# A change to a kernel

A Trainium2 kernel in raw Bass. Each change is traced through the code before it is run; then its result is given, and at the end why.

## The inputs

From the reference program:

~~~python
kernel_name = 'mk_adj_ffn_d1_adj_r2_58df77'
~~~

The reference program's inputs, by name, type and shape:

~~~text
x: float32 [3327, 256]
adj: float32 [3327, 3327]
L0_gnn_W: float32 [4, 64, 64]
L0_gnn_V: float32 [4, 2, 64, 1]
L0_gnn_enc_bn_gamma: float32 [256]
L0_gnn_enc_bn_beta: float32 [256]
L0_gnn_enc_mlp_W: float32 [256, 256]
L0_gnn_enc_mlp_b: float32 [256]
L0_gnn_enc_mlp_bn_gamma: float32 [256]
L0_gnn_enc_mlp_bn_beta: float32 [256]
L0_gnn_dec_mlp_W: float32 [256, 256]
L0_gnn_dec_mlp_b: float32 [256]
L0_gnn_dec_mlp_bn_gamma: float32 [256]
L0_gnn_dec_mlp_bn_beta: float32 [256]
L0_ffn_Wg: float32 [256, 8]
L0_ffn_bg: float32 [8]
L0_ffn_W1: float32 [8, 256, 1024]
L0_ffn_b1: float32 [8, 1024]
L0_ffn_W2: float32 [8, 1024, 256]
L0_ffn_b2: float32 [8, 256]
~~~

## The kernel

This version passes the check below. Parts that the changes do not touch are left out, as marked.

~~~python
from contextlib import ExitStack
import concourse.bass as bass
from concourse import mybir
F32 = mybir.dt.float32
U8 = mybir.dt.uint8
U32 = mybir.dt.uint32
ALU = mybir.AluOpType
ACT = mybir.ActivationFunctionType
P = 128
N = 3327
T = -(-N // P)
NP = T * P
F = 256
KT = F // P
H = 4
D = F // H
HALF = NP // 2
NB = 4
BLK = HALF // NB
BLOCKS = 2 * NB
PASSES = 4
E = 8
FF = 1024
FT = FF // P
TB = 2
FB = T // TB
LN_EPS = 1e-5
BN_EPS = 1e-6
TINY = 1e-30
AHEAD = 2
def build(nc, x, adj_t, w, wt, v, enc_g, enc_b, emw_t, emb, em_g, em_b, dmw_t, dmb, dm_g, dm_b,
          wg, bg, w1, b1, w2, b2, out):
    xw_dram = nc.dram_tensor("xw_scratch", [NP, F], F32, kind="Internal").ap()
    f1_dram = nc.dram_tensor("f1_scratch", [H, NP], F32, kind="Internal").ap()
    inv_dram = nc.dram_tensor("inv_scratch", [2 * PASSES, 2, HALF], F32, kind="Internal").ap()
    with ExitStack() as ctx:
        def sb(name, shape, dt=F32, scope=ctx):
            return scope.enter_context(nc.sbuf_tensor(name, shape, dt))
        def sem(name):
            return ctx.enter_context(nc.semaphore(name))
        ident = sb("ident", [P, P])
# ... lines 42 to 48 left out
        ENC_G, ENC_B, EMB, EM_G, EM_B, DMB, DM_G, DM_B = range(8)
        bg_sb = sb("bg_sb", [P, E])
        wg_sb = sb("wg_sb", [P, KT, E])
        b1_sb = sb("b1_sb", [P, E, FT])
# ... lines 53 to 58 left out
        bnmv = sb("bnmv", [P, KT, 2])
        bnsc = sb("bnsc", [P, KT, 4])
        den = sb("den", [P, 2 * HALF // P])
        eiota = sb("eiota", [P, E], U32)
        eidx = sb("eidx", [P, E])
        comb_t = sb("comb_t", [E, P * 2])
        buf_s = sb("buf_s", [P, 2, NP])
        buf_p = sb("buf_p", [P, 2, NP])
        buf_e = sb("buf_e", [P, 2, NP])
        xc = sb("xc", [P, KT, NP])
        stage = sb("stage", [P, 2, 3 * D])
        with ExitStack() as attn:
            mask = sb("mask", [P, T, HALF], U8, attn)
            f1b = sb("f1b", [P, 2, 2, HALF], F32, attn)
            raw = sb("raw", [P, 2, HALF], F32, attn)
            invb = sb("invb", [P, HALF], F32, attn)
        x1 = sb("x1", [P, T, F])
        w1_sb = sb("w1_sb", [P, 2, KT, FF])
        w2_sb = sb("w2_sb", [P, 2, FT, F])
        h_sb = sb("h_sb", [P, FT, TB * P])
        logits = sb("logits", [P, T, E])
        top = sb("top", [P, T, 8])
        topi = sb("topi", [P, T, 8], U32)
        topf = sb("topf", [P, T, 2])
        gate = sb("gate", [P, T, 4])
        hot = sb("hot", [P, 2, T, E])
        comb = sb("comb", [P, T, E])
        ps = ctx.enter_context(nc.psum_tensor("ps", [P, 8, 512], F32))
        x_loaded = [sem(f"x_loaded{i}") for i in range(2)]
        consts_loaded = sem("consts_loaded")
        zeroed = sem("zeroed")
        ident_made = sem("ident_made")
        wv_made = sem("wv_made")
        wv_copied = sem("wv_copied")
        dve_step = sem("dve_step")
# ... lines 94 to 123 left out
        h_done = sem("h_done")
# ... lines 125 to 130 left out
        x1_done = sem("x1_done")
        ln2_done = sem("ln2_done")
        tr2_done = sem("tr2_done")
        tr2_copied = sem("tr2_copied")
        lg_done = sem("lg_done")
        gate_exp = sem("gate_exp")
        gate_in = sem("gate_in")
        comb_done = sem("comb_done")
        ct_done = sem("ct_done")
        ct_copied = sem("ct_copied")
        b2_done = sem("b2_done")
        b2_added = sem("b2_added")
        w_loaded = [sem(f"w_loaded{i}") for i in range(2)]
        up_done = sem("up_done")
        relu_done = sem("relu_done")
        down_done = sem("down_done")
        y_added = sem("y_added")
        out_stored = sem("out_stored")
        NCONST = 0
        xtm = buf_s[:, :, :].rearrange("p a n -> p (a n)").rearrange("p (t f) -> p t f", f=F)
        ptm = buf_p[:, :, :].rearrange("p a n -> p (a n)").rearrange("p (t f) -> p t f", f=F)
        f1row = raw[0:H, :, :].rearrange("p a n -> p (a n)")
# ... lines 153 to 169 left out
        ALL_CONSTS = 16 * len(consts)
        STEPS = T * PASSES
        UNITS = KT * BLOCKS
        block = ctx.enter_context(nc.Block())
        @block.sync
        def _(sp):
            for i in range(2):
                sp.dma_start(xtm[:, i * T0:(i + 1) * T0, :], x_tm[:, i * T0:(i + 1) * T0, :]).then_inc(x_loaded[i], 16)
            sp.wait_ge(zeroed, 3)
            with nc.allow_non_contiguous_dma(reason="small vectors"):
                for dst, src in consts:
                    sp.dma_start(dst, src).then_inc(consts_loaded, 16)
            sp.wait_ge(xw_copied, T)
            sp.dma_start(xw_dram.rearrange("(t p) f -> p t f", p=P), ptm).then_inc(xw_stored, 16)
            sp.wait_ge(f1_copied, BLOCKS)
            sp.dma_start(f1_dram, f1row).then_inc(f1_stored, 16)
            def load_f1(gp):
                half, pair = gp % PASSES // 2, gp % 2
                if gp >= 2:
                    sp.wait_ge(tanh_done, 2 * T * (gp - 1))
                src = f1_dram[2 * pair:2 * pair + 2, half * HALF:(half + 1) * HALF]
                sp.dma_start(f1b[:, gp % 2, :, :], src.rearrange("(a h) n -> a h n", a=1).to_broadcast([P, 2, HALF])) \
                    .then_inc(f1b_loaded[gp % 2], 16)
            sp.wait_ge(f1_stored, 16)
            load_f1(0)
            sp.wait_ge(xw_stored, 16)
            for gp in range(2 * PASSES):
                pair = gp % 2
                if gp + 1 < 2 * PASSES:
                    load_f1(gp + 1)
                if gp == PASSES:
                    sp.wait_ge(emb_stored, 16)
                with sp.Fori(0, T // 2) as t:
                    for s in range(2):
                        sp.wait_ge(e_free, gp * T + t * 2 + s + 1)
                        sp.dma_start(
                            stage[:, s, :].rearrange("p (c d) -> p c d", d=D)[:, 0:3:2, :],
                            xw_dram[bass.ds(t * (2 * P) + s * P, P), pair * P:(pair + 1) * P]
                            .rearrange("p (c d) -> p c d", d=D)).then_inc(stage_loaded[s], 16)
                if gp == PASSES - 1:
                    sp.wait_ge(et_copied, T // 2)
                    sp.dma_start(xw_dram.rearrange("(t p) f -> p t f", p=P), xtm).then_inc(emb_stored, 16)
            sp.wait_ge(masked, 2 * STEPS + AHEAD)
            sp.wait_ge(xc_ready, 4 * PASSES)
            sp.dma_start(x1[:, :, :], x_tm).then_inc(res_loaded, 16)
            def load_expert(e, s):
                sp.dma_start(w1_sb[:, s, :, :], w1[bass.ds(e, 1)].rearrange("a (t p) f -> p (a t) f", p=P)).then_inc(w_loaded[s], 16)
                sp.dma_start(w2_sb[:, s, :, :], w2[bass.ds(e, 1)].rearrange("a (t p) f -> p (a t) f", p=P)).then_inc(w_loaded[s], 16)
            load_expert(0, 0)
            load_expert(1, 1)
            with sp.Fori(1, E // 2) as e2:
                for s in range(2):
                    sp.wait_ge(down_done, e2 * (2 * FB) + ((s - 1) * FB + 1))
                    load_expert(e2 * 2 + s, s)
            sp.wait_ge(y_added, E * FB + 1)
            sp.dma_start(out[0:(T - 1) * P, :].rearrange("(t p) f -> p t f", p=P), x1[:, 0:T - 1, :]).then_inc(out_stored, 16)
            sp.dma_start(out[(T - 1) * P:N, :], x1[0:N - (T - 1) * P, T - 1, :]).then_inc(out_stored, 16)
            sp.wait_ge(out_stored, 32)
        @block.gpsimd
        def _(pool):
            nc.gpsimd.memset(w_bd[:, :, :], 0.0).then_inc(zeroed, 1)
            nc.gpsimd.memset(wt_bd[:, :, :], 0.0).then_inc(zeroed, 1)
            nc.gpsimd.memset(v_bd[:, :, :], 0.0).then_inc(zeroed, 1)
            nc.gpsimd.memset(ident[:, :], 0.0).then_inc(zeroed, 1)
            nc.gpsimd.memset(stage[:, :, :], 1.0).then_inc(zeroed, 1)
            nc.gpsimd.iota(eiota[:, :], [[1, E]], base=0, channel_multiplier=0).then_inc(zeroed, 1)
            pool.wait_ge(zeroed, 6)
            nc.gpsimd.tensor_copy(eidx[:, :], eiota[:, :]).then_inc(ident_made, 1)
            nc.gpsimd.affine_select(out=ident[:, :], in_=ident[:, :], compare_op=ALU.not_equal, fill=1.0,
                                    base=0, pattern=[[-1, P]], channel_multiplier=1).then_inc(ident_made, 1)
            def load_masks(count, half, after):
                def load_pair(t):
                    for s in range(2):
                        if after is not None:
                            pool.wait_ge(masked, t * 2 + (after + s + 1 + AHEAD))
                        if count or not isinstance(t, int):
                            pool.wait_ge(mask_loaded[s], (t + count * (T // 2)) * 16)
                        pool.dma_start(mask[:, bass.ds(t * 2 + s, 1), :].rearrange("p a n -> p (a n)"),
                                       adj_t[bass.ds(t * (2 * P) + s * P, P), half * HALF:(half + 1) * HALF]) \
                            .then_inc(mask_loaded[s], 16)
                load_pair(0)
                with pool.Fori(1, T // 2) as t:
                    load_pair(t)
            def spread_inverse(gp):
                pool.wait_ge(raw_copied, 2 * NB * (gp + 1))
                for h in range(2):
                    row = D * (1 - h)
                    pool.dma_start(den[:, h * (HALF // P):(h + 1) * (HALF // P)],
                                   raw[row:row + 1, h, :]).then_inc(den_moved, 16)
                pool.wait_ge(inv_ready, gp + 1)
                for h in range(2):
                    pool.dma_start(inv_dram[gp, h].rearrange("(p c) -> p c", p=P),
                                   den[:, h * (HALF // P):(h + 1) * (HALF // P)]).then_inc(inv_stored, 16)
                pool.wait_ge(inv_stored, 32 * (gp + 1))
                for h in range(2):
                    pool.dma_start(invb[h * D:(h + 1) * D, :],
                                   inv_dram[gp, h:h + 1].to_broadcast([D, HALF])).then_inc(inv_spread, 16)
            load_masks(0, 0, None)
            for gp in range(2 * PASSES):
                if gp:
                    spread_inverse(gp - 1)
                if gp % 2 and gp + 1 < 2 * PASSES:
                    load_masks((gp + 1) // 2, (gp // 2 + 1) % 2, gp * T)
            spread_inverse(2 * PASSES - 1)
        @block.scalar
        def _(act):
            act.sem_inc(exp_done, 1)
            act.wait_ge(var_ready, 1)
            nc.scalar.activation(rstd[:, :], rstd[:, :], ACT.Sqrt).then_inc(std_ready, 1)
            def copy_transposed(t, done, copied, dst):
                act.wait_ge(done, t + 1)
                nc.scalar.activation(dst[:, :, t * P:(t + 1) * P],
                                     ps[:, t % 4, 0:F].rearrange("p (k n) -> p k n", k=KT), ACT.Copy).then_inc(copied, 1)
            for t in range(T):
                copy_transposed(t, tr_done, tr_copied, buf_e)
# ... lines 285 to 287 left out
            def tanh(gp, jt, s):
                act.wait_ge(exp_done, jt + gp * T if gp or not isinstance(jt, int) else max(jt, 1))
                for h in range(2):
                    col = jt * H + (gp % 2) * 2 + h
                    nc.scalar.activation(buf_s[:, s, h * HALF:(h + 1) * HALF], f1b[:, gp % 2, h, :], ACT.Tanh,
                                         bias=f2h[:, bass.ds(col, 1)], scale=0.5).then_inc(tanh_done, 1)
            def exp(step, s):
                act.wait_ge(tanh_done, step * 2 + 2)
                act.wait_ge(masked, step + 1)
                nc.scalar.activation(buf_p[:, s, :], buf_s[:, s, :], ACT.Exp, scale=0.5).then_inc(exp_done, 1)
# ... lines 298 to 311 left out
            def bn_sqrt(n):
                act.wait_ge(var_ready, n + 1)
                nc.scalar.activation(bnsc[:, :, 0], bnsc[:, :, 0], ACT.Sqrt).then_inc(std_ready, 1)
# ... lines 315 to 337 left out
            bn_sqrt(3)
            act.wait_ge(var_ready, 5)
            nc.scalar.activation(rstd[:, :], rstd[:, :], ACT.Sqrt).then_inc(std_ready, 1)
            for t in range(T):
                copy_transposed(t, tr2_done, tr2_copied, buf_e)
            act.wait_ge(gate_in, 1)
            nc.scalar.activation(gate[:, :, 1], gate[:, :, 0], ACT.Exp).then_inc(gate_exp, 1)
            with act.Fori(0, E) as e:
                with act.Fori(0, FB) as n:
                    for f in range(FT):
                        act.wait_ge(up_done, e * (FB * FT) + n * FT + (f // 2 * 2 + 2))
                        if f == 0:
                            act.wait_ge(down_done, e * FB + n + 1)
                        nc.scalar.activation(h_sb[:, f, :], ps[:, f // 2, (f % 2) * 256:(f % 2) * 256 + 256], ACT.Relu,
                                             bias=b1_sb[:, bass.ds(e, 1), f:f + 1].rearrange("p a b -> p (a b)")).then_inc(relu_done, 1)
        @block.vector
        def _(dve):
            steps = [0]
            def link(ins):
                steps[0] += 1
                ins.then_inc(dve_step, 1)
                dve.wait_ge(dve_step, steps[0])
            dve.sem_inc(masked, AHEAD)
            dve.sem_inc(y_added, 1)
            dve.wait_ge(consts_loaded, ALL_CONSTS)
            dve.wait_ge(ident_made, 2)
            def layer_norm(src, dst, n, done, loaded):
                for t in range(T):
                    if loaded is not None and t % T0 == 0:
                        dve.wait_ge(loaded[t // T0], 16)
                    last = nc.vector.bn_stats(stats[:, t, :], src[:, t, :])
                link(last)
                for t in range(T):
                    last = nc.vector.bn_aggr(mv[:, t, :], stats[:, t, :])
                link(last)
                nc.vector.tensor_scalar(rstd[:, :], mv[:, :, 1], LN_EPS, None, ALU.add).then_inc(var_ready, 1)
                dve.wait_ge(std_ready, n)
                link(nc.vector.reciprocal(rstd[:, :], rstd[:, :]))
                for t in range(T):
                    nc.vector.tensor_scalar(dst[:, t, :], src[:, t, :], mv[:, t, 0:1], rstd[:, t:t + 1],
                                            ALU.subtract, ALU.mult).then_inc(done, 1)
# ... lines 379 to 385 left out
            def mask_steps(gp, t0, t1):
                with dve.Fori(t0, t1) as t:
                    for s in range(2):
# ... lines 389 to 392 left out
                        nc.vector.tensor_tensor(
                            buf_e[:, s, :].rearrange("p (h n) -> p h n", h=2),
                            buf_p[:, s, :].rearrange("p (h n) -> p h n", h=2),
                            mask[:, bass.ds(t * 2 + s, 1), :].to_broadcast([P, 2, HALF]),
                            ALU.mult).then_inc(masked, 1)
            def invert(gp):
                dve.wait_ge(den_moved, 32 * (gp + 1))
                link(nc.vector.tensor_scalar(den[:, :], den[:, :], TINY, None, ALU.max))
                nc.vector.reciprocal(den[:, :], den[:, :]).then_inc(inv_ready, 1)
            def normalise(gp):
                dve.wait_ge(inv_spread, 32 * (gp + 1))
                half, pair = gp % PASSES // 2, gp % 2
                for h in range(2):
                    q = slice(h * D, (h + 1) * D)
                    nc.vector.tensor_tensor(xc[q, pair, half * HALF:(half + 1) * HALF], raw[q, h, :], invb[q, :],
                                            ALU.mult).then_inc(xc_ready, 1)
            def attention(a):
                for q in range(PASSES):
# ... lines 411 to 480 left out
            nc.vector.tensor_copy(topf[:, :, :], topi[:, :, 0:2])
            nc.vector.tensor_tensor(gate[:, :, 0], top[:, :, 1], top[:, :, 0], ALU.subtract).then_inc(gate_in, 1)
            dve.wait_ge(gate_exp, 1)
            link(nc.vector.tensor_scalar(gate[:, :, 2], gate[:, :, 1], 1.0, None, ALU.add))
            link(nc.vector.reciprocal(gate[:, :, 2], gate[:, :, 2]))
            link(nc.vector.tensor_tensor(gate[:, :, 3], gate[:, :, 2], gate[:, :, 1], ALU.mult))
            for k in range(2):
                link(nc.vector.tensor_tensor(hot[:, k, :, :], eidx[:, :].rearrange("p (a e) -> p a e", a=1).to_broadcast([P, T, E]),
                                             topf[:, :, k:k + 1].to_broadcast([P, T, E]), ALU.is_equal))
                link(nc.vector.tensor_tensor(hot[:, k, :, :], hot[:, k, :, :], gate[:, :, 2 + k:3 + k].to_broadcast([P, T, E]), ALU.mult))
            link(nc.vector.tensor_tensor(comb[:, :, :], hot[:, 0, :, :], hot[:, 1, :, :], ALU.add))
            dve.sem_inc(comb_done, 1)
            for t in range(T):
                dve.wait_ge(ct_done, t + 1)
                nc.vector.tensor_copy(comb_t[:, (t % 2) * P:(t % 2 + 1) * P], ps[0:E, 4 + t % 2, 0:P]).then_inc(ct_copied, 1)
                dve.wait_ge(b2_done, t + 1)
                nc.vector.tensor_tensor(x1[:, t, :], x1[:, t, :], ps[:, 6, 0:F], ALU.add).then_inc(b2_added, 1)
            dve.wait_ge(b2_added, T)
            with dve.Fori(0, E) as e:
                with dve.Fori(0, FB) as n:
                    dve.wait_ge(down_done, e * FB + n + 2)
                    for i in range(TB):
                        row = x1[:, bass.ds(n * TB + i, 1), :].rearrange("p a f -> p (a f)")
                        last = nc.vector.scalar_tensor_tensor(
                            row, ps[:, 4 + i, 0:F],
                            comb[:, bass.ds(n * TB + i, 1), bass.ds(e, 1)].rearrange("p a f -> p (a f)"), row, ALU.mult, ALU.add)
                    last.then_inc(y_added, 1)
        @block.tensor
        def _(pe):
            pe.sem_inc(e_free, AHEAD)
            pe.sem_inc(down_done, 1)
            pe.wait_ge(ident_made, 2)
            pe.wait_ge(consts_loaded, ALL_CONSTS)
            for k in range(KT):
                last = nc.tensor.matmul(ps[:, 7, k * 2 * H:(k + 1) * 2 * H], wt_bd[:, k, :], v_bd[:, k, :], start=True, stop=True)
            last.then_inc(wv_made, 1)
            def transposes(src, ready, done, copied):
                for t in range(T):
                    pe.wait_ge(ready, t + 1)
# ... lines 520 to 607 left out
            for t in range(T):
                if t >= 8:
                    pe.wait_ge(x1_done, t - 7)
                for k in range(KT):
                    last = nc.tensor.transpose(ps[:, t % 8, k * P:(k + 1) * P], xc[:, k, t * P:(t + 1) * P], ident[:, :])
                last.then_inc(ot_done, 1)
            pe.wait_ge(x1_done, T)
            transposes(ptm, ln2_done, tr2_done, tr2_copied)
            pe.wait_ge(tr2_copied, T)
            for t in range(T):
                for k in range(KT):
                    last = nc.tensor.matmul(ps[:, 7, t * E:(t + 1) * E], buf_e[:, k, t * P:(t + 1) * P], wg_sb[:, k, :],
                                            start=(k == 0), stop=(k == KT - 1))
            last.then_inc(lg_done, 1)
            pe.wait_ge(comb_done, 1)
            for t in range(T):
                if t >= 2:
                    pe.wait_ge(ct_copied, t - 1)
                nc.tensor.transpose(ps[0:E, 4 + t % 2, 0:P], comb[:, t, :], ident[:, :]).then_inc(ct_done, 1)
                pe.wait_ge(ct_copied, t + 1)
                if t:
                    pe.wait_ge(b2_added, t)
                nc.tensor.matmul(ps[:, 6, 0:F], comb_t[:, (t % 2) * P:(t % 2 + 1) * P], b2_sb[:, :], start=True, stop=True).then_inc(b2_done, 1)
            pe.wait_ge(b2_added, T)
            with pe.Fori(0, E // 2) as e2:
                for s in range(2):
                    with pe.Fori(0, FB) as n:
                        pe.wait_ge(w_loaded[s], (e2 + 1) * 32)
                        for f in range(FT):
                            for k in range(KT):
                                mm = nc.tensor.matmul(ps[:, f // 2, (f % 2) * 256:(f % 2) * 256 + 256], w1_sb[:, s, k, f * P:(f + 1) * P],
                                                      buf_e[:, k, bass.ds(n * (TB * P), TB * P)], start=(k == 0), stop=(k == KT - 1))
                            mm.then_inc(up_done, 1)
                        pe.wait_ge(relu_done, e2 * (2 * FB * FT) + n * FT + (s * FB * FT + FT))
                        pe.wait_ge(y_added, e2 * (2 * FB) + n + (s * FB + 1))
                        for i in range(TB):
                            for f in range(FT):
                                mm = nc.tensor.matmul(ps[:, 4 + i, 0:F], h_sb[:, f, i * P:(i + 1) * P], w2_sb[:, s, f, :],
                                                      start=(f == 0), stop=(f == FT - 1))
                        mm.then_inc(down_done, 1)
_OUT = ("out_dram", (N, F))
def kernel(x, adj, L0_gnn_W, L0_gnn_V, L0_gnn_enc_bn_gamma, L0_gnn_enc_bn_beta, L0_gnn_enc_mlp_W, L0_gnn_enc_mlp_b,
           L0_gnn_enc_mlp_bn_gamma, L0_gnn_enc_mlp_bn_beta, L0_gnn_dec_mlp_W, L0_gnn_dec_mlp_b,
# ... lines 651 to 671 left out
    for name, a in host.items():
        a = np.ascontiguousarray(np.asarray(a))
        arrays[f"in_{name}"] = a
        args[name] = nc.dram_tensor(f"in_{name}", a.shape, mybir.dt.from_np(a.dtype), kind="ExternalInput").ap()
    out = nc.dram_tensor(_OUT[0], _OUT[1], F32, kind="ExternalOutput").ap()
# ... lines 677 to 680 left out
~~~

## The check

Each version is built for the chip and then run in the instruction-level simulator with its race detector on. The run must end, and the outputs must be finite and agree with the reference within bounds. A version can fail by a data race, a semaphore race, a deadlock, NaN or inf, wrong values, a read of memory that it has not written, or a refusal by the build. The simulator fills memory that was never written with NaN and refuses most reads of bytes that still belong to an earlier tile.

## Change 1, to the kernel above

~~~diff
--- before.py
+++ after.py
@@ -4,6 +4,8 @@
 F32 = mybir.dt.float32
 U8 = mybir.dt.uint8
 U32 = mybir.dt.uint32
+I32 = mybir.dt.int32
+F16 = mybir.dt.float16
 ALU = mybir.AluOpType
 ACT = mybir.ActivationFunctionType
 P = 128
@@ -22,8 +24,14 @@
 E = 8
 FF = 1024
 FT = FF // P
-TB = 2
-FB = T // TB
+PAIRS = 2 * T
+S = PAIRS + E
+GRAN = 512
+WG = KT * FF // GRAN
+W_SCALE = 64.0
+X_SCALE = 4.0
+H_SCALE = W_SCALE * X_SCALE
+Y_SCALE = H_SCALE * W_SCALE
 LN_EPS = 1e-5
 BN_EPS = 1e-6
 TINY = 1e-30
@@ -32,6 +40,8 @@
           wg, bg, w1, b1, w2, b2, out):
     xw_dram = nc.dram_tensor("xw_scratch", [NP, F], F32, kind="Internal").ap()
     f1_dram = nc.dram_tensor("f1_scratch", [H, NP], F32, kind="Internal").ap()
+    xs_dram = nc.dram_tensor("expert_input_scratch", [S * P, F], F32, kind="Internal").ap()
+    ys_dram = nc.dram_tensor("expert_output_scratch", [S * P, F], F32, kind="Internal").ap()
     inv_dram = nc.dram_tensor("inv_scratch", [2 * PASSES, 2, HALF], F32, kind="Internal").ap()
     with ExitStack() as ctx:
         def sb(name, shape, dt=F32, scope=ctx):
@@ -59,30 +69,46 @@
         bnmv = sb("bnmv", [P, KT, 2])
         bnsc = sb("bnsc", [P, KT, 4])
         den = sb("den", [P, 2 * HALF // P])
-        eiota = sb("eiota", [P, E], U32)
-        eidx = sb("eidx", [P, E])
-        comb_t = sb("comb_t", [E, P * 2])
-        buf_s = sb("buf_s", [P, 2, NP])
+        b1s = sb("b1s", [P, E, FT])
+        stage = sb("stage", [P, 2, 3 * D])
+        with ExitStack() as later:
+            x1 = sb("x1", [P, T, F], F32, later)
+            w1p = sb("w1p", [P, E * WG + 1, 2 * GRAN], F16, later)
+        mask = sb("mask", [P, T, HALF], U8)
+        f1b = sb("f1b", [P, 2, 2, HALF])
+        raw = sb("raw", [P, 2, HALF])
+        invb = sb("invb", [P, HALF])
+        sb("pad", [P, (T * F * 4 + (E * WG + 1) * GRAN * 4 - T * HALF - 7 * HALF * 4) // 4])
+        with ExitStack() as later:
+            xt = sb("xt", [P, 2, F], F32, later)
+            xtp = sb("xtp", [P, 2, 2, KT, P], F16, later)
+            hb = sb("hb", [P, 2, FT * P], F32, later)
+            hp = sb("hp", [P, 2, 2, FT, P], F16, later)
+            ysb = sb("ysb", [P, 2, F], F32, later)
+            got = sb("got", [P, 4, F], F32, later)
+            w2p = sb("w2p", [P, E * WG + 1, 2 * GRAN], F16, later)
+            logits = sb("logits", [P, T, E], F32, later)
+            top = sb("top", [P, T, 8], F32, later)
+            topi = sb("topi", [P, T, 8], U32, later)
+            topf = sb("topf", [P, T, 2], F32, later)
+            count_u = sb("count_u", [P, S], U32, later)
+            count = sb("count", [P, S], F32, later)
+            gate = sb("gate", [P, T, 4], F32, later)
+            hot = sb("hot", [P, 2, T, E], F32, later)
+            comb = sb("comb", [P, T, E], F32, later)
+            both = sb("both", [P, T, E], F32, later)
+            pre = sb("pre", [P, 2, T, E], F32, later)
+            ends = sb("ends", [P, 6, E], F32, later)
+            slot = sb("slot", [P, 2, T], F32, later)
+            slot_u = sb("slot_u", [P, 2, T], U32, later)
+            eid = sb("eid", [P, S], I32, later)
+            before = sb("before", [P, P], F32, later)
+            ones = sb("ones", [P, P], F32, later)
+            comb_t = sb("comb_t", [E, P * 2], F32, later)
         buf_p = sb("buf_p", [P, 2, NP])
         buf_e = sb("buf_e", [P, 2, NP])
+        buf_s = sb("buf_s", [P, 2, NP])
         xc = sb("xc", [P, KT, NP])
-        stage = sb("stage", [P, 2, 3 * D])
-        with ExitStack() as attn:
-            mask = sb("mask", [P, T, HALF], U8, attn)
-            f1b = sb("f1b", [P, 2, 2, HALF], F32, attn)
-            raw = sb("raw", [P, 2, HALF], F32, attn)
-            invb = sb("invb", [P, HALF], F32, attn)
-        x1 = sb("x1", [P, T, F])
-        w1_sb = sb("w1_sb", [P, 2, KT, FF])
-        w2_sb = sb("w2_sb", [P, 2, FT, F])
-        h_sb = sb("h_sb", [P, FT, TB * P])
-        logits = sb("logits", [P, T, E])
-        top = sb("top", [P, T, 8])
-        topi = sb("topi", [P, T, 8], U32)
-        topf = sb("topf", [P, T, 2])
-        gate = sb("gate", [P, T, 4])
-        hot = sb("hot", [P, 2, T, E])
-        comb = sb("comb", [P, T, E])
         ps = ctx.enter_context(nc.psum_tensor("ps", [P, 8, 512], F32))
         x_loaded = [sem(f"x_loaded{i}") for i in range(2)]
         consts_loaded = sem("consts_loaded")
@@ -140,13 +166,45 @@
         ct_copied = sem("ct_copied")
         b2_done = sem("b2_done")
         b2_added = sem("b2_added")
-        w_loaded = [sem(f"w_loaded{i}") for i in range(2)]
+        small_free = sem("small_free")
+        tri_made = sem("tri_made")
+        hot_ready = sem("hot_ready")
+        pos_done = sem("pos_done")
+        slots_ready = sem("slots_ready")
+        filled = sem("filled")
+        scattered = sem("scattered")
+        w1_staged = [sem(f"w1_staged{e}") for e in range(E)]
+        w2_staged = [sem(f"w2_staged{e}") for e in range(E)]
+        w_high = sem("w_high")
+        w_low = sem("w_low")
+        b1_scaled = sem("b1_scaled")
+        xt_loaded = [sem(f"xt_loaded{i}") for i in range(2)]
+        xt_transposed = sem("xt_transposed")
+        x_high = sem("x_high")
+        x_low = sem("x_low")
         up_done = sem("up_done")
-        relu_done = sem("relu_done")
+        biased = sem("biased")
+        h_high = sem("h_high")
+        h_low = sem("h_low")
         down_done = sem("down_done")
-        y_added = sem("y_added")
+        y_copied = sem("y_copied")
+        ys_stored = [sem(f"ys_stored{i}") for i in range(2)]
+        gathered = [sem(f"gathered{i}") for i in range(4)]
+        combined = sem("combined")
         out_stored = sem("out_stored")
-        NCONST = 0
+        def wait(eng, semaphore, value):
+            if not isinstance(value, int) or value > 0:
+                eng.wait_ge(semaphore, value)
+        def tiles_in_flight(eng, step):
+            step(0, 0)
+            step(1, 1)
+            with eng.Fori(1, S // 2 - 1) as n:
+                step(n * 2, 0)
+                step(n * 2 + 1, 1)
+            step(S - 2, 0)
+            step(S - 1, 1)
+        def half_count(i, s, more=0):
+            return i // 2 + more if isinstance(i, int) else (i - s) // 2 + more
         xtm = buf_s[:, :, :].rearrange("p a n -> p (a n)").rearrange("p (t f) -> p t f", f=F)
         ptm = buf_p[:, :, :].rearrange("p a n -> p (a n)").rearrange("p (t f) -> p t f", f=F)
         f1row = raw[0:H, :, :].rearrange("p a n -> p (a n)")
@@ -170,6 +228,15 @@
         ALL_CONSTS = 16 * len(consts)
         STEPS = T * PASSES
         UNITS = KT * BLOCKS
+        def splits():
+            n = 0
+            for g in range(E * WG):
+                for w_sb, gg in ((w1p, g), (w2p, E * WG - 1 - g)):
+                    src = w_sb[:, gg + 1 if w_sb is w1p else gg, :].bitcast(F32)
+                    yield w_sb, gg, src, n
+                    n += 1
+        def w_sb_staged(w_sb, g):
+            return (w1_staged if w_sb is w1p else w2_staged)[g // WG]
         block = ctx.enter_context(nc.Block())
         @block.sync
         def _(sp):
@@ -212,19 +279,34 @@
             sp.wait_ge(masked, 2 * STEPS + AHEAD)
             sp.wait_ge(xc_ready, 4 * PASSES)
             sp.dma_start(x1[:, :, :], x_tm).then_inc(res_loaded, 16)
-            def load_expert(e, s):
-                sp.dma_start(w1_sb[:, s, :, :], w1[bass.ds(e, 1)].rearrange("a (t p) f -> p (a t) f", p=P)).then_inc(w_loaded[s], 16)
-                sp.dma_start(w2_sb[:, s, :, :], w2[bass.ds(e, 1)].rearrange("a (t p) f -> p (a t) f", p=P)).then_inc(w_loaded[s], 16)
-            load_expert(0, 0)
-            load_expert(1, 1)
-            with sp.Fori(1, E // 2) as e2:
-                for s in range(2):
-                    sp.wait_ge(down_done, e2 * (2 * FB) + ((s - 1) * FB + 1))
-                    load_expert(e2 * 2 + s, s)
-            sp.wait_ge(y_added, E * FB + 1)
-            sp.dma_start(out[0:(T - 1) * P, :].rearrange("(t p) f -> p t f", p=P), x1[:, 0:T - 1, :]).then_inc(out_stored, 16)
-            sp.dma_start(out[(T - 1) * P:N, :], x1[0:N - (T - 1) * P, T - 1, :]).then_inc(out_stored, 16)
-            sp.wait_ge(out_stored, 32)
+            for e in range(E):
+                dst = w1p[:, e * WG + 1:(e + 1) * WG + 1, :].rearrange("p g c -> p (g c)").bitcast(F32)
+                sp.dma_start(dst.rearrange("p (k f) -> p k f", k=KT), w1[e].rearrange("(k p) f -> p k f", p=P)).then_inc(w1_staged[e], 16)
+            for e in reversed(range(E)):
+                if e == E - 1:
+                    sp.wait_ge(h_done, 3 * UNITS)
+                    sp.wait_ge(x1_done, T)
+                if e == 3:
+                    sp.wait_ge(lg_done, 1)
+                dst = w2p[:, e * WG:(e + 1) * WG, :].rearrange("p g c -> p (g c)").bitcast(F32)
+                sp.dma_start(dst.rearrange("p (t f) -> p t f", t=FT), w2[e].rearrange("(t p) f -> p t f", p=P)).then_inc(w2_staged[e], 16)
+            sp.wait_ge(scattered, 16 * PAIRS)
+            def load_x(i, s):
+                wait(sp, xt_transposed, i - 1)
+                sp.dma_start(xt[:, s, :], xs_dram[bass.ds(i * P, P), :]).then_inc(xt_loaded[s], 16)
+            def step(i, s):
+                if not (isinstance(i, int) and i + 2 >= S):
+                    load_x(i + 2, s)
+                sp.wait_ge(y_copied, i + 1)
+                sp.dma_start(ys_dram[bass.ds(i * P, P), :], ysb[:, s, :]).then_inc(ys_stored[s], 16)
+            load_x(0, 0)
+            load_x(1, 1)
+            tiles_in_flight(sp, step)
+            for t in range(T):
+                rows = min(P, N - t * P)
+                sp.wait_ge(combined, 2 * (t + 1))
+                sp.dma_start(out[t * P:t * P + rows, :], x1[0:rows, t, :]).then_inc(out_stored, 16)
+            sp.wait_ge(out_stored, 16 * T)
         @block.gpsimd
         def _(pool):
             nc.gpsimd.memset(w_bd[:, :, :], 0.0).then_inc(zeroed, 1)
@@ -232,11 +314,15 @@
             nc.gpsimd.memset(v_bd[:, :, :], 0.0).then_inc(zeroed, 1)
             nc.gpsimd.memset(ident[:, :], 0.0).then_inc(zeroed, 1)
             nc.gpsimd.memset(stage[:, :, :], 1.0).then_inc(zeroed, 1)
-            nc.gpsimd.iota(eiota[:, :], [[1, E]], base=0, channel_multiplier=0).then_inc(zeroed, 1)
+            nc.gpsimd.memset(xc[:, :, :], 0.0).then_inc(zeroed, 1)
             pool.wait_ge(zeroed, 6)
-            nc.gpsimd.tensor_copy(eidx[:, :], eiota[:, :]).then_inc(ident_made, 1)
             nc.gpsimd.affine_select(out=ident[:, :], in_=ident[:, :], compare_op=ALU.not_equal, fill=1.0,
                                     base=0, pattern=[[-1, P]], channel_multiplier=1).then_inc(ident_made, 1)
+            fill = xs_dram.rearrange("(p s) f -> p (s f)", p=P)
+            for c in range(0, S, T):
+                n = min(T, S - c) * F
+                pool.dma_start(fill[:, c * F:c * F + n], xc[:, :, :].rearrange("p k n -> p (k n)")[:, 0:n],
+                               max_dma_last_dim=16384).then_inc(filled, 16)
             def load_masks(count, half, after):
                 def load_pair(t):
                     for s in range(2):
@@ -271,6 +357,31 @@
                 if gp % 2 and gp + 1 < 2 * PASSES:
                     load_masks((gp + 1) // 2, (gp // 2 + 1) % 2, gp * T)
             spread_inverse(2 * PASSES - 1)
+            pool.wait_ge(x1_done, T)
+            nc.gpsimd.iota(count_u[:, :], [[1, S]], base=0, channel_multiplier=0).then_inc(small_free, 1)
+            nc.gpsimd.memset(ones[:, :], 1.0).then_inc(small_free, 1)
+            pool.wait_ge(small_free, 2)
+            nc.gpsimd.tensor_copy(count[:, :], count_u[:, :]).then_inc(tri_made, 1)
+            nc.gpsimd.affine_select(out=before[:, :], in_=ones[:, :], compare_op=ALU.is_gt, fill=0.0,
+                                    base=0, pattern=[[1, P]], channel_multiplier=-1).then_inc(tri_made, 1)
+            pool.wait_ge(slots_ready, 1)
+            pool.wait_ge(ln2_done, T)
+            for t in range(T):
+                for k in range(2):
+                    nc.gpsimd.indirect_dma_start(
+                        out=xs_dram, out_offset=bass.IndirectOffsetOnAxis(ap=slot_u[:, k, t:t + 1], axis=0),
+                        in_=ptm[:, t, :], in_offset=None, bounds_check=S * P - 1, oob_is_err=False).then_inc(scattered, 16)
+            for s in range(2):
+                pool.wait_ge(ys_stored[s], 16 * (S // 2))
+            for t in range(T):
+                for k in range(2):
+                    n = 2 * t + k
+                    if n >= 4:
+                        pool.wait_ge(combined, n - 3)
+                    nc.gpsimd.indirect_dma_start(
+                        out=got[:, n % 4, :], out_offset=None,
+                        in_=ys_dram, in_offset=bass.IndirectOffsetOnAxis(ap=slot_u[:, k, t:t + 1], axis=0),
+                        bounds_check=S * P - 1, oob_is_err=False).then_inc(gathered[n % 4], 16)
         @block.scalar
         def _(act):
             act.sem_inc(exp_done, 1)
@@ -342,14 +453,36 @@
                 copy_transposed(t, tr2_done, tr2_copied, buf_e)
             act.wait_ge(gate_in, 1)
             nc.scalar.activation(gate[:, :, 1], gate[:, :, 0], ACT.Exp).then_inc(gate_exp, 1)
-            with act.Fori(0, E) as e:
-                with act.Fori(0, FB) as n:
-                    for f in range(FT):
-                        act.wait_ge(up_done, e * (FB * FT) + n * FT + (f // 2 * 2 + 2))
-                        if f == 0:
-                            act.wait_ge(down_done, e * FB + n + 1)
-                        nc.scalar.activation(h_sb[:, f, :], ps[:, f // 2, (f % 2) * 256:(f % 2) * 256 + 256], ACT.Relu,
-                                             bias=b1_sb[:, bass.ds(e, 1), f:f + 1].rearrange("p a b -> p (a b)")).then_inc(relu_done, 1)
+            for w_sb, g, src, n in splits():
+                act.wait_ge(w_sb_staged(w_sb, g), 16)
+                if n >= 2:
+                    act.wait_ge(w_low, n - 1)
+                nc.scalar.activation(w_sb[:, g, 0:GRAN] if w_sb is w1p else w_sb[:, g + 1, 0:GRAN],
+                                     src, ACT.Copy, scale=W_SCALE).then_inc(w_high, 1)
+            def x_half(i, s):
+                act.wait_ge(xt_transposed, i + 1)
+                wait(act, up_done, i - 1)
+                nc.scalar.activation(xtp[:, s, 0, :, :], ps[:, 6 + s, 0:F].rearrange("p (k n) -> p k n", k=KT), ACT.Copy,
+                                     scale=X_SCALE).then_inc(x_high, 1)
+            def h_half(i, s):
+                act.wait_ge(biased, i + 1)
+                wait(act, down_done, i - 1)
+                nc.scalar.activation(hp[:, s, 0, :, :], hb[:, s, :].rearrange("p (f n) -> p f n", f=FT), ACT.Relu).then_inc(h_high, 1)
+            def step(i, s):
+                last = isinstance(i, int) and i + 2 >= S
+                if not last:
+                    x_half(i + 2, s)
+                if not last or i + 1 < S:
+                    h_half(i + 1, 1 - s)
+                act.wait_ge(down_done, i + 1)
+                if not isinstance(i, int) or i >= 2:
+                    act.wait_ge(ys_stored[s], half_count(i, s) * 16)
+                nc.scalar.activation(ysb[:, s, :], ps[:, 4 + s, 0:F], ACT.Copy, scale=1.0 / Y_SCALE).then_inc(y_copied, 1)
+            act.wait_ge(scattered, 16 * PAIRS)
+            x_half(0, 0)
+            x_half(1, 1)
+            h_half(0, 0)
+            tiles_in_flight(act, step)
         @block.vector
         def _(dve):
             steps = [0]
@@ -358,9 +491,8 @@
                 ins.then_inc(dve_step, 1)
                 dve.wait_ge(dve_step, steps[0])
             dve.sem_inc(masked, AHEAD)
-            dve.sem_inc(y_added, 1)
             dve.wait_ge(consts_loaded, ALL_CONSTS)
-            dve.wait_ge(ident_made, 2)
+            dve.wait_ge(ident_made, 1)
             def layer_norm(src, dst, n, done, loaded):
                 for t in range(T):
                     if loaded is not None and t % T0 == 0:
@@ -401,6 +533,8 @@
                 nc.vector.reciprocal(den[:, :], den[:, :]).then_inc(inv_ready, 1)
             def normalise(gp):
                 dve.wait_ge(inv_spread, 32 * (gp + 1))
+                if gp == 0:
+                    dve.wait_ge(filled, 16 * -(-S // T))
                 half, pair = gp % PASSES // 2, gp % 2
                 for h in range(2):
                     q = slice(h * D, (h + 1) * D)
@@ -484,32 +618,110 @@
             link(nc.vector.tensor_scalar(gate[:, :, 2], gate[:, :, 1], 1.0, None, ALU.add))
             link(nc.vector.reciprocal(gate[:, :, 2], gate[:, :, 2]))
             link(nc.vector.tensor_tensor(gate[:, :, 3], gate[:, :, 2], gate[:, :, 1], ALU.mult))
+            dve.wait_ge(tri_made, 2)
             for k in range(2):
-                link(nc.vector.tensor_tensor(hot[:, k, :, :], eidx[:, :].rearrange("p (a e) -> p a e", a=1).to_broadcast([P, T, E]),
-                                             topf[:, :, k:k + 1].to_broadcast([P, T, E]), ALU.is_equal))
-                link(nc.vector.tensor_tensor(hot[:, k, :, :], hot[:, k, :, :], gate[:, :, 2 + k:3 + k].to_broadcast([P, T, E]), ALU.mult))
-            link(nc.vector.tensor_tensor(comb[:, :, :], hot[:, 0, :, :], hot[:, 1, :, :], ALU.add))
-            dve.sem_inc(comb_done, 1)
+                last = nc.vector.tensor_tensor(hot[:, k, :, :], count[:, 0:E].rearrange("p (a e) -> p a e", a=1).to_broadcast([P, T, E]),
+                                               topf[:, :, k:k + 1].to_broadcast([P, T, E]), ALU.is_equal)
+            link(last)
+            nc.vector.tensor_tensor(both[:, :, :], hot[:, 0, :, :], hot[:, 1, :, :], ALU.add).then_inc(hot_ready, 1)
+            for k in range(2):
+                last = nc.vector.tensor_tensor(pre[:, k, :, :], hot[:, k, :, :], gate[:, :, 2 + k:3 + k].to_broadcast([P, T, E]), ALU.mult)
+            link(last)
+            nc.vector.tensor_tensor(comb[:, :, :], pre[:, 0, :, :], pre[:, 1, :, :], ALU.add).then_inc(comb_done, 1)
+            dve.wait_ge(comb_done, 1)
+            dve.wait_ge(pos_done, 1)
+            totals = ps[:, 5, 0:T * E].rearrange("p (t e) -> p t e", e=E)
+            ranks = ps[:, 4, 0:T * E].rearrange("p (t e) -> p t e", e=E)
+            link(nc.vector.tensor_copy(pre[:, 0, :, :], totals))
+            cur, d = 0, 1
+            while d < T:
+                nc.vector.tensor_copy(pre[:, 1 - cur, 0:d, :], pre[:, cur, 0:d, :])
+                link(nc.vector.tensor_tensor(pre[:, 1 - cur, d:T, :], pre[:, cur, d:T, :], pre[:, cur, 0:T - d, :], ALU.add))
+                cur, d = 1 - cur, 2 * d
+            TILES, SUM, FIRST = 0, 1, 3
+            full = ps[:, 3, 0:E * T].rearrange("p (e m) -> p e m", e=E)
+            past = ps[:, 2, 0:S * E].rearrange("p (s e) -> p s e", e=E)
+            eid_f = ps[:, 1, 0:S]
+            link(nc.vector.tensor_scalar(ends[:, 5, :], pre[:, cur, T - 1, :], 1.0 / P, None, ALU.mult))
+            link(nc.vector.tensor_tensor(full, ends[:, 5, :].rearrange("p (e a) -> p e a", a=1).to_broadcast([P, E, T]),
+                                         count[:, 0:T].rearrange("p (a m) -> p a m", a=1).to_broadcast([P, E, T]), ALU.is_gt))
+            link(nc.vector.tensor_reduce(ends[:, TILES, :], full, mybir.AxisListType.X, ALU.add))
+            link(nc.vector.tensor_copy(ends[:, SUM, :], ends[:, TILES, :]))
+            at, d = SUM, 1
+            while d < E:
+                to = SUM + 1 if at == SUM else SUM
+                nc.vector.tensor_copy(ends[:, to, 0:d], ends[:, at, 0:d])
+                link(nc.vector.tensor_tensor(ends[:, to, d:E], ends[:, at, d:E], ends[:, at, 0:E - d], ALU.add))
+                at, d = to, 2 * d
+            link(nc.vector.tensor_tensor(ends[:, FIRST, :], ends[:, at, :], ends[:, TILES, :], ALU.subtract))
+            link(nc.vector.tensor_scalar(ends[:, FIRST + 1, :], ends[:, FIRST, :], float(P), None, ALU.mult))
+            link(nc.vector.tensor_tensor(pre[:, cur, :, :], pre[:, cur, :, :], totals, ALU.subtract))
+            link(nc.vector.tensor_tensor(pre[:, cur, :, :], pre[:, cur, :, :], ranks, ALU.add))
+            link(nc.vector.tensor_tensor(pre[:, cur, :, :], pre[:, cur, :, :],
+                                         ends[:, FIRST + 1, :].rearrange("p (a e) -> p a e", a=1).to_broadcast([P, T, E]), ALU.add))
+            for k in range(2):
+                link(nc.vector.tensor_tensor(pre[:, 1 - cur, :, :], pre[:, cur, :, :], hot[:, k, :, :], ALU.mult))
+                link(nc.vector.tensor_reduce(slot[:, k, :], pre[:, 1 - cur, :, :], mybir.AxisListType.X, ALU.add))
+            nc.vector.tensor_copy(slot_u[:, :, :], slot[:, :, :]).then_inc(slots_ready, 1)
+            link(nc.vector.tensor_tensor(past, count[:, :].rearrange("p (s a) -> p s a", a=1).to_broadcast([P, S, E]),
+                                         ends[:, at, :].rearrange("p (a e) -> p a e", a=1).to_broadcast([P, S, E]), ALU.is_ge))
+            link(nc.vector.tensor_reduce(eid_f, past, mybir.AxisListType.X, ALU.add))
+            link(nc.vector.tensor_scalar(eid_f, eid_f, float(E - 1), None, ALU.min))
+            nc.vector.tensor_copy(eid[:, :], eid_f).then_inc(slots_ready, 1)
+            nc.vector.tensor_scalar(b1s[:, :, :], b1_sb[:, :, :], H_SCALE, None, ALU.mult).then_inc(b1_scaled, 1)
+            for w_sb, g, src, n in splits():
+                dve.wait_ge(w_high, n + 1)
+                at_g = g if w_sb is w1p else g + 1
+                nc.vector.scalar_tensor_tensor(w_sb[:, at_g, GRAN:2 * GRAN], src, W_SCALE, w_sb[:, at_g, 0:GRAN],
+                                               ALU.mult, ALU.subtract).then_inc(w_low, 1)
             for t in range(T):
                 dve.wait_ge(ct_done, t + 1)
                 nc.vector.tensor_copy(comb_t[:, (t % 2) * P:(t % 2 + 1) * P], ps[0:E, 4 + t % 2, 0:P]).then_inc(ct_copied, 1)
                 dve.wait_ge(b2_done, t + 1)
                 nc.vector.tensor_tensor(x1[:, t, :], x1[:, t, :], ps[:, 6, 0:F], ALU.add).then_inc(b2_added, 1)
-            dve.wait_ge(b2_added, T)
-            with dve.Fori(0, E) as e:
-                with dve.Fori(0, FB) as n:
-                    dve.wait_ge(down_done, e * FB + n + 2)
-                    for i in range(TB):
-                        row = x1[:, bass.ds(n * TB + i, 1), :].rearrange("p a f -> p (a f)")
-                        last = nc.vector.scalar_tensor_tensor(
-                            row, ps[:, 4 + i, 0:F],
-                            comb[:, bass.ds(n * TB + i, 1), bass.ds(e, 1)].rearrange("p a f -> p (a f)"), row, ALU.mult, ALU.add)
-                    last.then_inc(y_added, 1)
+            def x_half(i, s):
+                dve.wait_ge(x_high, i + 1)
+                nc.vector.scalar_tensor_tensor(xtp[:, s, 1, :, :].rearrange("p k n -> p (k n)"), ps[:, 6 + s, 0:F], X_SCALE,
+                                               xtp[:, s, 0, :, :].rearrange("p k n -> p (k n)"), ALU.mult, ALU.subtract).then_inc(x_low, 1)
+            def add_bias(i, s):
+                e = nc.vector.value_load(eid[0:1, bass.ds(i, 1)], min_val=0, max_val=E - 1)
+                dve.wait_ge(up_done, i + 1)
+                wait(dve, h_low, i - 1)
+                nc.vector.tensor_tensor(hb[:, s, :].rearrange("p (f n) -> p f n", f=FT),
+                                        ps[:, 2 * s:2 * s + 2, :].rearrange("p b (f n) -> p (b f) n", n=P),
+                                        b1s[:, bass.ds(e, 1), :].rearrange("p a f -> p (a f)").rearrange("p (f a) -> p f a", a=1).to_broadcast([P, FT, P]),
+                                        ALU.add).then_inc(biased, 1)
+            def h_half(i, s):
+                dve.wait_ge(h_high, i + 1)
+                nc.vector.scalar_tensor_tensor(hp[:, s, 1, :, :].rearrange("p f n -> p (f n)"), hb[:, s, :], 0.0,
+                                               hp[:, s, 0, :, :].rearrange("p f n -> p (f n)"), ALU.max, ALU.subtract).then_inc(h_low, 1)
+            def step(i, s):
+                last = isinstance(i, int) and i + 2 >= S
+                if not last or i + 1 < S:
+                    add_bias(i + 1, 1 - s)
+                if not last:
+                    x_half(i + 2, s)
+                if not last or i + 1 < S:
+                    h_half(i + 1, 1 - s)
+            dve.wait_ge(slots_ready, 2)
+            dve.wait_ge(b1_scaled, 1)
+            x_half(0, 0)
+            x_half(1, 1)
+            add_bias(0, 0)
+            h_half(0, 0)
+            tiles_in_flight(dve, step)
+            for t in range(T):
+                for k in range(2):
+                    n = 2 * t + k
+                    dve.wait_ge(gathered[n % 4], 16 * (n // 4 + 1))
+                    if n:
+                        dve.wait_ge(combined, n)
+                    nc.vector.scalar_tensor_tensor(x1[:, t, :], got[:, n % 4, :], gate[:, t, 2 + k:3 + k], x1[:, t, :],
+                                                   ALU.mult, ALU.add).then_inc(combined, 1)
         @block.tensor
         def _(pe):
             pe.sem_inc(e_free, AHEAD)
-            pe.sem_inc(down_done, 1)
-            pe.wait_ge(ident_made, 2)
+            pe.wait_ge(ident_made, 1)
             pe.wait_ge(consts_loaded, ALL_CONSTS)
             for k in range(KT):
                 last = nc.tensor.matmul(ps[:, 7, k * 2 * H:(k + 1) * 2 * H], wt_bd[:, k, :], v_bd[:, k, :], start=True, stop=True)
@@ -619,6 +831,11 @@
                     last = nc.tensor.matmul(ps[:, 7, t * E:(t + 1) * E], buf_e[:, k, t * P:(t + 1) * P], wg_sb[:, k, :],
                                             start=(k == 0), stop=(k == KT - 1))
             last.then_inc(lg_done, 1)
+            pe.wait_ge(tri_made, 2)
+            pe.wait_ge(hot_ready, 1)
+            nc.tensor.matmul(ps[:, 4, 0:T * E], before[:, :], both[:, :, :].rearrange("p t e -> p (t e)"), start=True, stop=True)
+            nc.tensor.matmul(ps[:, 5, 0:T * E], ones[:, :], both[:, :, :].rearrange("p t e -> p (t e)"), start=True, stop=True).then_inc(pos_done, 1)
+            pe.wait_ge(slots_ready, 1)
             pe.wait_ge(comb_done, 1)
             for t in range(T):
                 if t >= 2:
@@ -629,22 +846,50 @@
                     pe.wait_ge(b2_added, t)
                 nc.tensor.matmul(ps[:, 6, 0:F], comb_t[:, (t % 2) * P:(t % 2 + 1) * P], b2_sb[:, :], start=True, stop=True).then_inc(b2_done, 1)
             pe.wait_ge(b2_added, T)
-            with pe.Fori(0, E // 2) as e2:
-                for s in range(2):
-                    with pe.Fori(0, FB) as n:
-                        pe.wait_ge(w_loaded[s], (e2 + 1) * 32)
-                        for f in range(FT):
-                            for k in range(KT):
-                                mm = nc.tensor.matmul(ps[:, f // 2, (f % 2) * 256:(f % 2) * 256 + 256], w1_sb[:, s, k, f * P:(f + 1) * P],
-                                                      buf_e[:, k, bass.ds(n * (TB * P), TB * P)], start=(k == 0), stop=(k == KT - 1))
-                            mm.then_inc(up_done, 1)
-                        pe.wait_ge(relu_done, e2 * (2 * FB * FT) + n * FT + (s * FB * FT + FT))
-                        pe.wait_ge(y_added, e2 * (2 * FB) + n + (s * FB + 1))
-                        for i in range(TB):
-                            for f in range(FT):
-                                mm = nc.tensor.matmul(ps[:, 4 + i, 0:F], h_sb[:, f, i * P:(i + 1) * P], w2_sb[:, s, f, :],
-                                                      start=(f == 0), stop=(f == FT - 1))
-                        mm.then_inc(down_done, 1)
+            def transpose_x(i, s):
+                pe.wait_ge(xt_loaded[s], half_count(i, s, 1) * 16)
+                wait(pe, x_low, i - 1)
+                for k in range(KT):
+                    last = nc.tensor.transpose(ps[:, 6 + s, k * P:(k + 1) * P], xt[:, s, k * P:(k + 1) * P], ident[:, :])
+                last.then_inc(xt_transposed, 1)
+            HALVES = ((0, 0), (0, 1), (1, 0))
+            def up(i, s):
+                e = nc.tensor.value_load(eid[0:1, bass.ds(i, 1)], min_val=0, max_val=E - 1)
+                pe.wait_ge(x_low, i + 1)
+                wait(pe, biased, i - 1)
+                for f in range(FT):
+                    for n, (a, b) in enumerate(HALVES):
+                        for k in range(KT):
+                            g = k * (WG // KT) + f // 4
+                            mm = nc.tensor.matmul(ps[:, 2 * s + f // 4, f % 4 * P:(f % 4 + 1) * P],
+                                                  w1p[:, bass.ds(e * WG + g, 1), a * GRAN + f % 4 * P:a * GRAN + (f % 4 + 1) * P]
+                                                  .rearrange("p a c -> p (a c)"),
+                                                  xtp[:, s, b, k, :], start=(n == 0 and k == 0), stop=(n == 2 and k == KT - 1))
+                mm.then_inc(up_done, 1)
+            def down(i, s):
+                e = nc.tensor.value_load(eid[0:1, bass.ds(i, 1)], min_val=0, max_val=E - 1)
+                pe.wait_ge(h_low, i + 1)
+                wait(pe, y_copied, i - 1)
+                for n, (a, b) in enumerate(HALVES):
+                    for f in range(FT):
+                        mm = nc.tensor.matmul(ps[:, 4 + s, 0:F], hp[:, s, b, f, :],
+                                              w2p[:, bass.ds(e * WG + f // 2 + 1, 1), a * GRAN + f % 2 * F:a * GRAN + (f % 2 + 1) * F]
+                                              .rearrange("p a c -> p (a c)"),
+                                              start=(n == 0 and f == 0), stop=(n == 2 and f == FT - 1))
+                mm.then_inc(down_done, 1)
+            def step(i, s):
+                last = isinstance(i, int) and i + 2 >= S
+                if not last:
+                    transpose_x(i + 2, s)
+                if not last or i + 1 < S:
+                    up(i + 1, 1 - s)
+                down(i, s)
+            pe.wait_ge(slots_ready, 2)
+            pe.wait_ge(w_low, 2 * E * WG)
+            transpose_x(0, 0)
+            transpose_x(1, 1)
+            up(0, 0)
+            tiles_in_flight(pe, step)
 _OUT = ("out_dram", (N, F))
 def kernel(x, adj, L0_gnn_W, L0_gnn_V, L0_gnn_enc_bn_gamma, L0_gnn_enc_bn_beta, L0_gnn_enc_mlp_W, L0_gnn_enc_mlp_b,
            L0_gnn_enc_mlp_bn_gamma, L0_gnn_enc_mlp_bn_beta, L0_gnn_dec_mlp_W, L0_gnn_dec_mlp_b,
~~~

### Trace

1. Hunks in order.
 - Constants: PAIRS=52, S=60, GRAN=512, WG=4, with scales 64, 4, 256 and 16384.
 - DRAM scratch: `xs_dram` and `ys_dram`, 7680 rows each.
 - SBUF: two `later` overlays, `pad`, `b1s`; `buf_s` moves behind `buf_e`.
 - Semaphores and `tiles_in_flight`; `splits`.
 - SP: weight staging, x loads, y stores, out stores.
 - Pool: zero fill, `count`, `ones`, `before`, scatter, gather.
 - ACT and DVE: fp16 splits and tile steps; DVE also computes slots in banks 1 to 5.
 - PE: rank matmuls (banks 4, 5), tile pipeline (0-3 up, 4-5 down, 6-7 transpose).

2. First overlay. x1 is 26*256*4 = 26624 B and w1p is 33*2048 = 67584 B, together 94208. Beneath lie mask 43264, f1b 26624, raw 13312 and invb 6656, together 89856, so `pad` is 4352 B and the ends meet. Is old data still live when w1 lands? SP first waits `masked, 2 * STEPS + AHEAD` (so exp, hence tanh and f1b, are done) and `xc_ready, 4 * PASSES` = 16, the last reads of raw and invb in `normalise`. Bodies of elu and batch_norm are left out; no printed line uses raw later.

3. Second overlay. xt 2048 + xtp 2048 + hb 8192 + hp 8192 + ysb 2048 + got 4096 = 26624, exactly buf_p. w2p covers buf_e, buf_s and the first 14336 B of xc. The small tensors come to 11488 B and end at 25824 of xc's 26624. Even with a little alignment they stay inside. The full SBUF total cannot be formed: constant allocations are left out. The visible peak grows by about 3.5 KB (pad and b1s added, comb_t, eiota and eidx removed from the permanent part), with the large regions at 200704 B. This remains a residual risk.

4. Are buf_p users safe? SP and ACT wait `scattered, 16 * PAIRS` = 832, the exact total of 52 DMAs, before writing xt and xtp. The scatter follows `slots_ready`, which follows PE's `pos_done`, issued after the tr2 transposes read ptm. DVE writes to xtp follow x_high. Ordered.

5. w2 staging. Expert 7 occupies w2p bytes 57344-65536 (xc), 6 reaches buf_s, 5 and 4 lie in buf_s, and 3 starts at 24576, inside buf_e. `x1_done, T` covers the last xc reads (ot transposes); `if e == 3: sp.wait_ge(lg_done, 1)` covers buf_e. `h_done, 3 * UNITS` = 48 depends on omitted increments; bn_sqrt(3) fits three batch norms, but the count is not proved by printed lines.

6. In-place split. For w1, g=0 reads granule 1 and writes 0; g=1 reads 2 and writes 1. ACT at n waits `w_low, n - 1`, meaning splits 0..n-2 are finished, and the previous w1 split is n-2. Last w1: g=31, n=62, reads 32, writes 31. w2 runs downward: 31 into 32, finally 0 into 1. Is the right staged semaphore used? w1 granule gg+1 belongs to expert gg//4, w2 granule gg also. DVE waits w_high n+1. All 64 increments match PE's `w_low, 2 * E * WG`.

7. Layout after splitting. w1 is k-major, so granule k*2+f//4 and column f%4*128 is right. w2 is t*256+f, so granule f//2, plus 1 for the shift, column f%2*256. Scales: 64*4 = 256 for h with b1s at 256; 256*64 = 16384 undone by ACT. fp16 overflow would need h near 255, and LN bounds the input to 16*4=64.

8. Zero fill. xc memset is the sixth `zeroed` increment, and Pool waits for 6. Chunks are 6656, 6656 and 2048 elements; filled = 48. `normalise(0)` waits 16*3 = 48 before overwriting xc. Pool's scatter inherits the order from DVE's later slots_ready. `ident_made` drops to one producer and both printed waits drop to 1.

9. Slot arithmetic. `before` keeps 1 where column > partition, so the rank counts earlier tokens. The prefix over T runs d=1,2,4,8,16, ending cur=1. Tiles per expert compare total/128 > m for m=0..25; two distinct choices cap the total at 3328, i.e. 26. Sum of ceilings is at most 59, below S=60. The E prefix goes 1→2→1→2, FIRST is row 3, row 4 is scaled, row 5 total. No row collides. Slots are unique, so the scatter has no duplicate rows, which the Trainium skill's DMA page requires.

10. PSUM legality. past is 480 columns, full 208, both within 512. The Trainium skill's PSUM page says a second PSUM tensor input on VectorE reads as zero: every new op has at most one (totals, ranks, ps with xtp, ps with b1s). Writes there are fp32. PE does not touch 4/5 again before `slots_ready, 1`; DVE's banks 1-3 finish before slots_ready 2, and PE waits 2 before up(0).

11. Pipeline start. PE: tr0, tr1, up0, then tr2 (x_low 1), up1 (x_low 2), down0 (h_low 1). DVE: xl0, xl1, bias0, hl0, bias1 (up_done 2), xl2 (x_high 3), hl1. ACT: xh0, xh1, hh0, xh2 (transposed 3, up_done 1), hh1 (biased 2), y0 (down_done 1). Is there a cycle? ACT's hh1 needs bias1, needing up1, needing x_low 2 only. Each wait points to earlier work.

12. Middle i=10, s=0: xt load for 12 waits xt_transposed 11, transpose_x(12) waits xt_loaded[0] 112 = 7 loads and x_low 11, up(11) waits biased 10 (tile 9 freed banks 2,3), down(10) waits y_copied 9, and ACT waits ys_stored[0] 80 = five stores. End: the loop covers 2..57; 58 does up(59) and hh59, 59 only down and y. Pool waits 480 = 30 stores per slot.

13. Accumulation groups: in each up bank four 128-column groups run one after another, so a later start does not break an unfinished sum.

14. Gather: got slot n%4 waits combined n-3, releasing user n-4. gathered waits 16*(n//4+1), with one DMA in flight per semaphore. DVE's removed `b2_added, T` wait is replaced by PE's same wait followed by up_done. Out store t waits combined 2(t+1).

15. DVE's b2 loop now follows the splits; PE waits at ct_copied, while the splits need only SP staging and ACT. SP needs h_done, x1_done and lg_done, all issued earlier by PE and DVE. No printed cycle.

16. Weighing: no fault is established. Riskiest access is w2 staging over live buf_e, closed by `sp.wait_ge(lg_done, 1)`. Remaining doubts are total space, the h_done total, and the handling of unordered indirect scatters to disjoint rows. Forecast: a pass.

Verdict before the run: it passes the check (chance of passing: 76 in 100).

### Result

The version passed the check.

## Why change 1 passed

A near version failed with a data race:

~~~text
RaceCondition: Single-core race (core 0)
READ(count) without proper synchronization with prior op WRITE(count) which is Pool instruction #171, but this READ is only synchronized with Pool instructions through #12.
Prior Instruction I-784 :  PL TensorCopy wait:S[small_free]>=2 out=[dt.float32@count_set:[[60, 128], [1, 60]]] in=[dt.uint32@count_u_set:[[60, 128], [1, 60]]]  update:S[tri_made]++1
Current Instruction I-3865 : DVE TensorTensor wait:S[dve_step]>=86 out=[dt.float32@hot_set:[[416, 128], [1, 208]]] in=[dt.float32@count_set:[[60, 128], [0, 26], [1, 8]], dt.float32@topf_set:[[52, 128], [2, 26], [0, 8]]] op=AluOpType.is_equal 
~~~

From that version to this one:

~~~diff
--- before.py
+++ after.py
@@ -619,4 +619,5 @@
             link(nc.vector.reciprocal(gate[:, :, 2], gate[:, :, 2]))
             link(nc.vector.tensor_tensor(gate[:, :, 3], gate[:, :, 2], gate[:, :, 1], ALU.mult))
+            dve.wait_ge(tri_made, 2)
             for k in range(2):
                 last = nc.vector.tensor_tensor(hot[:, k, :, :], count[:, 0:E].rearrange("p (a e) -> p a e", a=1).to_broadcast([P, T, E]),
~~~

The easiest place to break is the expert-index table. The old comparison read `eidx`, made by Pool at the start and covered by `dve.wait_ge(ident_made, 2)`. The new one reads `count[:, 0:E]`, which Pool writes only after `pool.wait_ge(x1_done, T)` and `small_free` 2. On DVE, gating needs `lg_done`, `gate_exp` and its own `dve_step` chain, and none of these involves this Pool work.

The added `dve.wait_ge(tri_made, 2)` orders the pair. `tri_made` has two Pool increments, the copy to `count` and the `affine_select` to `before`, so the full total 2 includes the copy.

The near version lacks exactly that line. Its message names I-784, the Pool TensorCopy writing `count` (Pool #171), and I-3865, the DVE is_equal, waiting only `dve_step` >= 86 and synchronized with Pool through #12. PE's own `pe.wait_ge(tri_made, 2)` comes too late for this read: DVE meets `pos_done` only after `hot` is made. The later reads of `count` for `full` and `past` do come after `pos_done`.

The rule, from the message, is that a read needs a synchronization path from the write on the other engine. The Trainium skill's overview agrees that engines meet only through semaphores. The pass covers the simulator; a chip run of either version is not run.

The trace in hindsight. The forecast was right, but the trace did not close the deciding risk: step 9 uses the expert tables without asking who wrote `count`, and no step quotes `dve.wait_ge(tri_made, 2)`. Steps 5, 6, 10 and 12 do close other real risks, and their counts recompute.

One statement is too strong: step 11, "needing up1, needing x_low 2 only". On PE's queue `up(1)` also stands behind `transpose_x(2, 0)`, which waits `xt_loaded[0]` at 32 and `x_low` at 1. There is still no cycle, since that load needs only `xt_transposed` 1.

The `h_done` total in step 5 and the space total in step 3 rested on left-out lines. The result settles both for this build and simulator, as well as the checker's view of the indirect scatters.

To carry over. When a change replaces a table made at start-up with one that another engine makes late, check that each consuming engine waits for the new producer before its first read; a wait on a third engine helps only if the reader has already synchronized with that engine.
